# A change to a kernel

A Trainium2 kernel in raw Bass. Each change is traced through the code before it is run; then its result is given, and at the end why.

## The inputs

From the reference program:

~~~python
kernel_name = 'mk_hybrid_d2_jaxref_r8_948e2f'
~~~

The reference program's inputs, by name, type and shape:

~~~text
L0_attn_a_x: float32 [2, 1024, 128]
L0_attn_a_query_proj: float32 [16, 64, 128]
L0_attn_a_key_proj: float32 [128, 64]
L0_attn_a_value_proj: float32 [128, 64]
L0_attn_a_output_proj: float32 [128, 16, 64]
L0_attn_b_w_q: float32 [16, 64, 128]
L0_attn_b_w_k: float32 [16, 64, 128]
L0_attn_b_w_v: float32 [16, 64, 128]
L0_attn_b_w_o: float32 [128, 1024]
L0_ffn_weight: float32 [128, 128]
L0_ffn_bias: float32 [128]
L1_attn_a_Wq: float32 [128, 16, 64]
L1_attn_a_Wkv_down: float32 [128, 32]
L1_attn_a_Wk_up: float32 [32, 16, 64]
L1_attn_a_Wv_up: float32 [32, 16, 64]
L1_attn_a_Wout: float32 [16, 64, 128]
L1_attn_b_Q_w: float32 [16, 128, 64]
L1_attn_b_Q_b: float32 [16, 64]
L1_attn_b_K_w: float32 [16, 128, 64]
L1_attn_b_K_b: float32 [16, 64]
L1_attn_b_V_w: float32 [16, 128, 64]
L1_attn_b_V_b: float32 [16, 64]
L1_attn_b_O_w: float32 [16, 64, 128]
L1_attn_b_O_b: float32 [128]
L1_ffn_router: float32 [128, 8]
L1_ffn_experts_gate: float32 [8, 128, 64]
L1_ffn_experts_up: float32 [8, 128, 64]
L1_ffn_experts_down: float32 [8, 64, 128]
L1_ffn_shared_gate: float32 [128, 128]
L1_ffn_shared_up: float32 [128, 128]
L1_ffn_shared_down: float32 [128, 128]
~~~

## The kernel

This version passes the check below. Parts that the changes do not touch are left out, as marked.

~~~python
import numpy as np
import concourse.bass as bass
from concourse import mybir
# ... lines 4 to 9 stand in the diff
AX = mybir.AxisListType
B, S, D = 2, 1024, 128
T = B * S
P = 128
TILES = T // P
BANK = 512
GROUPS = T // BANK
TPG = BANK // P
H, HD = 16, 64
PAIRS = H // 2
LATENT = 32
EXPERTS, ED = 8, 64
CHUNKS = EXPERTS * ED // P + 1
QB = 32
NQ = D // QB
FP6_MAX = 7.5
EPS = 1e-5
# ... lines 27 to 37 stand in the diff
    with ExitStack() as ctx:
        def sem(name):
            semaphores.append(nc.alloc_semaphore(name=name))
            return semaphores[-1]
        yield ctx, sem
    nc.clear_and_free_semaphores(semaphores)
# ... lines 44 to 53 stand in the diff
        x_in, w_in = sem("x_in"), sem("w_in")
        zeroed, consts = sem("zeroed"), sem("consts")
        vchain, wq_ready, wt_done, latent_mm = sem("vchain0"), sem("wq_ready"), sem("wt_done"), sem("latent_mm")
# ... lines 57 to 75 stand in the diff
            sp.dma_start(m.router[:], dram["router"]).then_inc(x_in, 16)
            sp.dma_start(m.gate[:], dram["gate"]).then_inc(x_in, 16)
            sp.dma_start(m.up[:], dram["up"]).then_inc(x_in, 16)
# ... lines 79 to 85 stand in the diff
        @block.gpsimd
        def _(pool):
            pool.memset(m.ident[:], 0.0).then_inc(zeroed, 1)
            pool.memset(m.ident16[:], 0.0).then_inc(zeroed, 1)
            pool.memset(m.causal[:], 0.0).then_inc(zeroed, 1)
# ... lines 91 to 94 left out
            pool.memset(wo_eff, 0.0).then_inc(consts, 1)
# ... lines 96 to 103 left out
            pool.affine_select(out=m.spread[:], in_=m.spread[:], compare_op=ALU.is_ge, fill=0.0, base=0,
                               pattern=[[1, EXPERTS * ED]], channel_multiplier=-ED).then_inc(consts, 1)
            pool.wait_ge(consts, 6)
            pool.affine_select(out=m.spread[:], in_=m.spread[:], compare_op=ALU.is_ge, fill=0.0, base=ED - 1,
                               pattern=[[-1, EXPERTS * ED]], channel_multiplier=ED).then_inc(consts, 1)
        @block.vector
        def _(dve):
# ... lines 111 to 120 stand in the diff
            for h in range(H):
                last = nc.tensor.matmul(m.ps[:, 0, h * LATENT:(h + 1) * LATENT], wq_t[:, h, :], k_up_t[:, h, :],
                                        start=True, stop=True)
            last.then_inc(latent_mm, 1)
            for h in range(H):
                rows, bank, at = HD * (h % 2), 1 + h // 8, (h // 2) % 4 * D
# ... lines 127 to 129 left out
            pe.wait_ge(wq_ready, 1)
            pe.wait_ge(consts, 3)
            nc.tensor.transpose(m.ps[:, 4, 0:P], wdeq[:], m.ident[:]).then_inc(wt_done, 1)
        @block.scalar
        def _(act):
            act.wait_ge(latent_mm, 1)
            for e in range(2):
                act.activation(wq_eff[:, :, :, e, :],
                               m.ps[:, 0, :].rearrange("p (n h c) -> p n h c", h=2, c=LATENT), ACT.Copy)\
                    .then_inc(latent_copied, 1)
            act.wait_ge(latent_mm, 2)
            act.wait_ge(consts, 7)
            for rows in (slice(0, LATENT), slice(HD, HD + LATENT)):
                act.activation(wo_eff[rows], m.ps[rows, 1:3, :].rearrange("p b (n c) -> p (b n) c", c=D), ACT.Copy)\
# ... lines 144 to 203 stand in the diff
                    for t in range(TPG):
# ... lines 205 to 253 stand in the diff
            return new_sem(f"{name}_{tag}")
        w_in = [sem("w_in0"), sem("w_in1")]
        kv_in = sem("kv_in")
        shared_mm, shared_high, shared_low = sem("shared_mm"), sem("shared_high"), sem("shared_low")
        wo_in = sem("wo_in")
# ... lines 259 to 263 left out
        split = sem("split")
# ... lines 265 to 267 left out
        inverted = sem("inverted")
        weighing = sem("weighing")
        weighed = sem("weighed")
        turned = [sem("turned0"), sem("turned1")]
        copied = [sem("copied0"), sem("copied1")]
        mixed = sem("mixed")
# ... lines 274 to 276 left out
        valued = sem("valued")
        valued_out = sem("valued_out")
        score = [m.ps[:, 0:2, :].rearrange("p b c -> p (b c)"), m.ps[:, 2:4, :].rearrange("p b c -> p (b c)")]
        turned_ps, mix, small = (m.ps[:, 4, :], m.ps[:, 5, :]), m.ps[:, 6, :], m.ps[:, 7, :]
# ... lines 281 to 289 stand in the diff
            tile = (r // 8) * TPG + r % 4
            return r // 8, (r // 4) % 2, r % 4, tile, (tile + 1 if causal else S // P)
        def tiles_of(r):
            return row(r)[4]
        def groups(r):
            tiles = tiles_of(r)
# ... lines 296 to 314 left out
        def _(sp):
            def load(slot, n):
                sp.dma_start(a.q_w[:, slot, :], w["wq"][n].rearrange("n p c -> p (n c)")).then_inc(w_in[slot], 16)
# ... lines 318 to 342 left out
            def n0(n):
# ... lines 344 to 361 left out
        def _(pe):
            def scores(h, r):
                _, head, _, tile, tiles = row(r)
                batch, at = key_at(h, head)
                if r == 0:
                    pe.wait_ge(split, per_half * h.i + per_half)
                    if not shared:
                        pe.wait_ge(doubled, 64 * h.i)
                pe.wait_ge(exped, ROWS * h.i + r - 1)
                out, queries = score[r % 2], q[:, h.parity, head, tile * P:(tile + 1) * P]
                for lo in range(0, tiles * P, BANK):
                    hi = min(lo + BANK, tiles * P)
                    diagonal = causal and hi == tiles * P
                    last = nc.tensor.matmul(out[:, lo:hi], queries, k_hi[:, batch, at, lo:hi], start=True,
                                            stop=latent and not diagonal)
                    if not latent:
                        last = nc.tensor.matmul(out[:, lo:hi], queries, k_lo[:, batch, at, lo:hi], start=False,
                                                stop=not diagonal)
                    if diagonal:
                        last = nc.tensor.matmul(out[:, hi - P:hi], m.ident16[:], m.causal[:], start=False, stop=True)
                last.then_inc(scored, 1)
            def turn(h, r):
                pe.wait_ge(weighed, ROWS * h.i + r + 1)
                for bank, ks in groups(r).items():
# ... lines 386 to 392 stand in the diff
                for k in ks:
                    if k == 0:
                        for bank in range(2):
                            pe.wait_ge(copied[bank], nth(bank, h.i, 8 * s + 8))
                        if not shared:
                            pe.wait_ge(valued_out, 2 * h.i + 2)
                        pe.wait_ge(mixed_out, 2 * h.i + s)
                    lo = max(0, k - s * TPG) * P if causal else 0
                    for head in range(2):
                        last = nc.tensor.matmul(mix[HD * head:HD * head + HD, lo:BANK],
                                                v[:, h.parity, k, value_columns(head)], p_t[:, s, head, k, lo:BANK],
                                                start=k == 0, stop=k == key_tiles - 1, skip_group_check=True)
                    if k == key_tiles - 1:
                        last.then_inc(mixed, 1)
            def push(h, piece):
                kind, c = pieces[piece]
                weights = (a.k_w if kind else a.q_w)[:, h.parity, :]
                if piece == 0:
                    pe.wait_ge(w_in[h.parity], loads * h.n + loads)
                    pe.wait_ge(added, 2 * (h.i - 2) + 3)
                else:
                    pe.wait_ge(split, per_half * h.i + piece)
                at = h.parity * S + c * BANK
                nc.tensor.matmul(small, weights, m.xn_t[:, at:at + BANK], start=True, stop=True).then_inc(pushed, 1)
            def project_out(h, s, last=False):
                pe.wait_ge(mixed_out, 2 * h.i + s + 1)
                if s == 1 and last:
                    pe.wait_ge(added, 2 * h.i + 3)
                elif s == 1:
                    pe.wait_ge(split, per_half * (h.i + 2) + per_half)
                elif shared:
                    pe.wait_ge(added, 2 * h.i + 2)
                else:
                    pe.wait_ge(valued_out, 2 * (h.i + 1) + 2)
                nc.tensor.matmul(small, a.o_w[:], a.mixed_sb[:], start=True, stop=True).then_inc(projected, 1)
# ... lines 428 to 430 left out
            def values(h, part):
                if part == 0:
                    pe.wait_ge(added, 2 * (h.i - 2) + 4)
                else:
                    pe.wait_ge(valued_out, 2 * h.i + 1)
                for t in range(TPG):
                    at = h.parity * S + part * BANK + t * P
                    last = nc.tensor.matmul(small[:, t * P:(t + 1) * P], m.xn_t[:, at:at + P],
                                            a.v_w[:, h.parity, :], start=True, stop=True)
                last.then_inc(valued, 1)
# ... lines 441 to 460 stand in the diff
                for b in range(B):
                    for c in range(S // BANK):
                        i, at = 2 * b + c, b * S + c * BANK
                        nc.tensor.matmul(m.ps[:, i, :], a.k_w[:, 0, 0:P], m.xn_t[:, at:at + BANK],
                                         start=True, stop=True).then_inc(shared_mm, 1)
                for b in range(B):
                    for t in range(S // P):
                        at = b * S + t * P
# ... lines 469 to 479 left out
            if not shared:
                for part in range(2):
                    pe.wait_ge(split, per_half + 1 + part)
                    for t in range(TPG):
                        at = part * BANK + t * P
# ... lines 485 to 497 left out
        SCALE = HD ** -0.5
        def parts(h, piece):
# ... lines 500 to 509 left out
        def _(act):
            def round_high(h, piece, src=small, first=False):
                kind = pieces[piece][0]
                if not first:
                    act.wait_ge(scored, ROWS * (h.i - 1))
                act.wait_ge(shifted if biased else pushed, per_half * h.i + piece + 1)
                for rows, _, high, _ in parts(h, piece):
                    last = act.activation(place(high[0], rows, high[1]), (full if biased else src)[rows, :],
                                          ACT.Copy, scale=1.0 if biased or kind else SCALE)
                last.then_inc(rounded, 1)
# ... lines 520 to 530 stand in the diff
                if 0 in groups(r):
                    ks = groups(r)[0]
                    act.wait_ge(turned[0], nth(0, h.i, r) + 1)
                    act.wait_ge(mixed, 2 * h.i + 1 + s)
                    act.activation(p_t[:, s, head, ks[0]:ks[-1] + 1, slot * P:(slot + 1) * P],
                                   turned_ps[0][:, 0:len(ks) * P].rearrange("p (k c) -> p k c", c=P), ACT.Copy)\
                        .then_inc(copied[0], 1)
            def mix_out(h, s):
                act.wait_ge(mixed, 2 * h.i + s + 3)
                act.wait_ge(projected, 2 * h.i + s + 2)
                act.activation(a.mixed_sb[:], mix, ACT.Identity, bias=a.v_bias[:, 0:1]).then_inc(mixed_out, 1)
            def values_out(h, part):
                act.wait_ge(valued, 2 * h.i + part + 1)
                act.wait_ge(mixed, 2 * (h.i - 2) + 4)
                act.activation(v[:, h.parity, part * TPG:(part + 1) * TPG, :],
                               small.rearrange("p (t c) -> p t c", c=P), ACT.Copy).then_inc(valued_out, 1)
# ... lines 547 to 564 stand in the diff
                    for c in range(S // BANK):
                        i, cols = 2 * b + c, slice(c * BANK, (c + 1) * BANK)
                        act.wait_ge(shared_mm, i + 1)
                        act.activation(k_hi[:, b, 0, cols], m.ps[:, i, :], ACT.Copy).then_inc(shared_high, 1)
                for b in range(B):
                    act.wait_ge(valued, b + 1)
                    act.activation(v[:, b, :, 0:HD], m.ps[:, 4 + b, :].rearrange("p (t c) -> p t c", c=HD),
                                   ACT.Copy).then_inc(valued_out, 1)
            for i in range(per_half):
                round_high(Half(0, 0), i, m.ps[:, FIRST_BANKS[i], :], first=True)
            if not shared:
                for part in range(2):
                    act.wait_ge(valued, 2 + part + 1)
# ... lines 578 to 587 left out
        def _(dve):
            def low_part(h, piece, src=small):
                kind = pieces[piece][0]
                scale = 1.0 if kind else SCALE
                if biased:
                    if piece == 0:
                        dve.wait_ge(w_in[h.parity], loads * h.n + loads)
                    dve.wait_ge(pushed, per_half * h.i + piece + 1)
                    dve.wait_ge(split, per_half * h.i + piece)
                    column = a.qk_bias[:, h.parity, kind:kind + 1]
                    nc.vector.tensor_scalar(full[:], src, column, scale, ALU.add, ALU.mult).then_inc(shifted, 1)
                    dve.wait_ge(shifted, per_half * h.i + piece + 1)
                dve.wait_ge(rounded, per_half * h.i + piece + 1)
                for rows, others, high, low in parts(h, piece):
                    high_rows, dst = place(high[0], rows, high[1]).bitcast(F32), place(low[0], others, low[1])
                    if biased:
                        last = nc.vector.tensor_tensor(dst, full[rows, :], high_rows, ALU.subtract)
                    else:
                        last = nc.vector.scalar_tensor_tensor(dst, src[rows, :], scale, high_rows,
                                                              ALU.mult, ALU.subtract)
                last.then_inc(split, 1)
# ... lines 609 to 619 stand in the diff
                    ks = groups(r)[1]
                    dve.wait_ge(turned[1], nth(1, h.i, r) + 1)
                    dve.wait_ge(mixed, 2 * h.i + 1 + s)
                    nc.vector.tensor_copy(p_t[:, s, head, ks[0]:ks[-1] + 1, slot * P:(slot + 1) * P],
                                          turned_ps[1][:, 0:len(ks) * P].rearrange("p (k c) -> p k c", c=P))\
                        .then_inc(copied[1], 1)
            def add_out(h, s):
                dve.wait_ge(projected, 2 * h.i + s + 3)
                at = h.parity * S + s * BANK
                nc.vector.tensor_tensor(m.y_t[:, at:at + BANK], m.y_t[:, at:at + BANK], small, ALU.add)\
                    .then_inc(added, 1)
# ... lines 631 to 643 stand in the diff
                                    ALU.mult, ALU.add).then_inc(cleared, 1)
            if shared:
                for b in range(B):
                    for c in range(S // BANK):
                        i, cols = 2 * b + c, slice(c * BANK, (c + 1) * BANK)
                        dve.wait_ge(shared_high, i + 1)
                        for rows in (slice(32, 64), slice(96, P)) if latent else (slice(0, P),):
                            last = nc.vector.tensor_tensor((k_hi if latent else k_lo)[rows, b, 0, cols],
# ... lines 652 to 665 left out
        def _(pool):
            for one, count in ((scored, ROWS), (pushed, per_half), (shifted, per_half), (rounded, per_half),
# ... lines 668 to 670 left out
                pool.sem_inc(one, count)
            if not shared:
                pool.sem_inc(valued, 2)
                pool.sem_inc(valued_out, 2)
            def half(h, last):
                for r in range(ROWS):
# ... lines 677 to 684 stand in the diff
    def __init__(self, n, b):
        self.n, self.b, self.i, self.parity = n, b, HALVES * n + b + 1, b
    def before(self):
# ... lines 688 to 690 left out
    def next(self):
        return Half(self.n, 1) if self.b == 0 else Half(self.n + 1, 0)
def moe_phase(nc, m, tag):
    with phase(nc) as (ctx, new_sem):
        def sem(name):
            return new_sem(f"{name}_{tag}")
        def sb(name, shape):
            return ctx.enter_context(nc.sbuf_tensor(f"{name}_{tag}", shape, F32))
        routed, shifted, exped, weights_ready = sem("routed"), sem("shifted"), sem("exped"), sem("weights_ready")
        weights_turned, weights_out, vchain = sem("weights_turned"), sem("weights_out"), sem("vchain")
# ... lines 701 to 713 left out
        steps = [(g, c) for g in range(GROUPS) for c in range(CHUNKS)]
        shared = CHUNKS - 1
# ... lines 716 to 718 left out
        def _(pe):
# ... lines 720 to 773 left out
        def _(act):
# ... lines 775 to 791 left out
        def _(dve):
            link = chain(dve, vchain)
# ... lines 794 to 830 left out
def final_phase(nc, m, out):
    with phase(nc) as (ctx, sem):
        y_back, done, stored = (sem(n) for n in ("y_back_out", "done_out", "stored_out"))
        block = ctx.enter_context(nc.Block())
        @block.tensor
        def _(pe):
            for g in range(GROUPS):
                for t in range(TPG):
                    at = g * BANK + t * P
# ... lines 840 to 842 left out
        def _(dve):
            for g in range(GROUPS):
                tiles = slice(g * TPG, (g + 1) * TPG)
# ... lines 846 to 849 left out
        def _(sp):
            for g in range(GROUPS):
                tiles = slice(g * TPG, (g + 1) * TPG)
                sp.wait_ge(done, g + 1)
                sp.dma_start(out.rearrange("(t p) d -> p t d", p=P)[:, tiles, :], m.x[:, tiles, :])\
                    .then_inc(stored, 16)
            sp.wait_ge(stored, 16 * GROUPS)
class Buffers:
    pass
def build(nc, dram, out):
    with ExitStack() as ctx:
        def sb(name, shape, dt=F32):
            return ctx.enter_context(nc.sbuf_tensor(name, shape, dt))
        m, a = Buffers(), Buffers()
        m.ps = ctx.enter_context(nc.psum_tensor("ps", [P, 8, BANK], F32))
        m.x = sb("x", [P, TILES, D])
        m.xn_t = sb("xn_t", [P, T])
        m.y_t = sb("y_t", [P, T])
        m.ident, m.ident16 = sb("ident", [P, P]), sb("ident16", [P, P], BF16)
        m.causal = sb("causal", [P, P], BF16)
# ... lines 870 to 875 left out
        m.gate, m.up = sb("gate", [P, CHUNKS * P]), sb("up", [P, CHUNKS * P])
        m.down = sb("down", [P, CHUNKS, D])
        a.q_w, a.k_w = sb("q_w", [P, B, P]), sb("k_w", [P, B, P])
        a.v_w, a.o_w = sb("v_w", [P, B, P]), sb("o_w", [P, D])
        a.qk_bias, a.v_bias = sb("qk_bias", [P, B, 2]), sb("v_bias", [P, 1])
        a.q = sb("q", [P, B, 2, S], F32R)
# ... lines 882 to 910 stand in the diff
    return np.ascontiguousarray(np.asarray(w).reshape(PAIRS, 2, D, HD).transpose(0, 2, 1, 3).reshape(PAIRS, D, P))
def kernel(**inputs):
    import concourse.bacc as bacc
# ... lines 914 to 940 left out
    arrays, dram = {}, {}
    for name, value in laid.items():
        arrays[f"in_{name}"] = np.ascontiguousarray(value)
        dram[name] = nc.dram_tensor(f"in_{name}", value.shape, F32, kind="ExternalInput").ap()
    dram["wq_latent"] = nc.dram_tensor("wq_latent", (PAIRS, D, P), F32, kind="Internal").ap()
    dram["wo_latent"] = nc.dram_tensor("wo_latent", (PAIRS, P, D), F32, kind="Internal").ap()
# ... lines 947 to 950 left out
~~~

## The check

Each version is built for the chip and then run in the instruction-level simulator with its race detector on. The run must end, and the outputs must be finite and agree with the reference within bounds. A version can fail by a data race, a semaphore race, a deadlock, NaN or inf, wrong values, a read of memory that it has not written, or a refusal by the build. The simulator fills memory that was never written with NaN and refuses most reads of bytes that still belong to an earlier tile.

## Change 1, to the kernel above

~~~diff
--- before.py
+++ after.py
@@ -4,6 +4,7 @@
 from contextlib import ExitStack, contextmanager
 F32 = mybir.dt.float32
 F32R = mybir.dt.float32r
+I32 = mybir.dt.int32
 BF16 = mybir.dt.bfloat16
 ALU = mybir.AluOpType
 ACT = mybir.ActivationFunctionType
@@ -27,11 +28,26 @@
 MASKED = -1e30
 ROWS = 16
 FIRST_BANKS = (0, 1, 2, 3, 4, 5)
+RING = 4
 LAG = 3
-PUSH_ROWS = (3, 5, 7, 9)
-SET1_ROW, SET0_ROW = LAG, 8 + LAG
-SET0 = {True: ([0], [1], [2], [3], []), False: ([0], [1, 2], [3, 4], [5, 6], [7])}
 HALVES = B
+class Plan:
+    def __init__(self, push, values, out, mix1, mix0, mixed, order="sktm", act="xhcev", dve="mialc"):
+        self.push = push
+        self.values = values
+        self.out = out
+        self.mix1 = mix1
+        self.mix0 = mix0
+        self.mixed = mixed
+        self.act = act
+        self.dve = dve
+        self.order = order
+PLANS = {
+    "a0": Plan((3, 5), (), (1, 12), (3, 3, 4, 5, 6, 7, 8, 9), (11, 12, 12, 13, 13, 14, 14, 15), (0, 10)),
+    "a1": Plan((3, 5, 7, 9), (13, 14), (1, 12), (3, 3, 4, 5, 6, 7, 8, 9), (11, 12, 13, 14), (0, 10)),
+    "a2": Plan((3, 5), (), (1, 12), (3, 3, 4, 5, 6, 7, 8, 9), (11, 12, 13, 14), (0, 10)),
+    "a3": Plan((3, 5, 7, 9), (13, 14), (1, 12), (3, 3, 4, 5, 6, 7, 8, 9), (11, 12, 13, 14), (0, 10)),
+}
 @contextmanager
 def phase(nc):
     semaphores = []
@@ -44,10 +60,11 @@
     nc.all_engine_barrier()
 def chain(engine, sem):
     count = [0]
-    def link(ins):
+    def link(ins, behind=0):
         count[0] += 1
         ins.then_inc(sem, 1)
-        engine.wait_ge(sem, count[0])
+        if count[0] > behind:
+            engine.wait_ge(sem, count[0] - behind)
     return link
 def setup_phase(nc, m, a, dram):
     with phase(nc) as (ctx, sem):
@@ -57,19 +74,20 @@
         latent_in, latent_copied, latent_stored = sem("latent_in"), sem("latent_copied"), sem("latent_stored")
         wfp = ctx.enter_context(nc.sbuf_tensor("wfp", [P, D], F32))
         wdeq = ctx.enter_context(nc.sbuf_tensor("wdeq", [P, D], F32))
-        wq_t = ctx.enter_context(nc.sbuf_tensor("wq_t", [HD, H, D], F32))
-        k_up_t = ctx.enter_context(nc.sbuf_tensor("k_up_t", [HD, H, LATENT], F32))
-        v_up_t = ctx.enter_context(nc.sbuf_tensor("v_up_t", [HD, H, LATENT], F32))
-        w_out = ctx.enter_context(nc.sbuf_tensor("w_out", [HD, H, D], F32))
-        wq_eff = m.scratch[:, 1024:2048].rearrange("p (n h e c) -> p n h e c", h=2, e=2, c=LATENT)
-        wo_eff = m.scratch[:, 2048:3072].rearrange("p (n c) -> p n c", c=D)
-        tmp = [m.scratch[:, n * D:(n + 1) * D] for n in range(5)], quant_scales(nc, ctx, "w", NQ)
+        at, latent_weights = 2048, []
+        for width in (D, LATENT, LATENT, D):
+            latent_weights.append(m.scratch[0:HD, at:at + H * width].rearrange("p (h c) -> p h c", c=width))
+            at += H * width
+        wq_t, k_up_t, v_up_t, w_out = latent_weights
+        wq_eff = m.scratch[:, 0:1024].rearrange("p (n h e c) -> p n h e c", h=2, e=2, c=LATENT)
+        wo_eff = m.scratch[:, 1024:2048].rearrange("p (n c) -> p n c", c=D)
+        buffers = quant_buffers(nc, ctx, m, "w", at, NQ)
         block = ctx.enter_context(nc.Block())
         @block.sync
         def _(sp):
             sp.dma_start(wfp[:], dram["ffn_w"]).then_inc(w_in, 16)
             for dst, src in ((wq_t, "wq_t"), (k_up_t, "k_up_t"), (v_up_t, "v_up_t"), (w_out, "w_out")):
-                sp.dma_start(dst[:], dram[src]).then_inc(latent_in, 16)
+                sp.dma_start(dst, dram[src]).then_inc(latent_in, 16)
             sp.dma_start(m.x[:], dram["x"].rearrange("(t p) d -> p t d", p=P)).then_inc(x_in, 16)
             sp.dma_start(m.ffn_bias[:], dram["ffn_b4"]).then_inc(x_in, 16)
             sp.dma_start(m.o_bias[:], dram["o_bias"]).then_inc(x_in, 16)
@@ -79,7 +97,7 @@
             sp.dma_start(m.down[:], dram["down"]).then_inc(x_in, 16)
             sp.wait_ge(latent_copied, 4)
             sp.dma_start(dram["wq_latent"].rearrange("n p c -> p n c"),
-                         m.scratch[:, 1024:2048].rearrange("p (n c) -> p n c", c=P)).then_inc(latent_stored, 16)
+                         m.scratch[:, 0:1024].rearrange("p (n c) -> p n c", c=P)).then_inc(latent_stored, 16)
             sp.dma_start(dram["wo_latent"].rearrange("n p c -> p n c"), wo_eff).then_inc(latent_stored, 16)
             sp.wait_ge(latent_stored, 2 * 16)
             sp.wait_ge(x_in, 7 * 16)
@@ -111,10 +129,10 @@
             link = chain(dve, vchain)
             nc.vector.memset(a.p_t[:, 1], 0.0)
             nc.vector.memset(a.v[:, 1], 0.0)
-            nc.vector.memset(a.p[:, 1:4], 0.0)
+            nc.vector.memset(a.p[:], 0.0)
             nc.vector.memset(a.total[:], 1.0)
             dve.wait_ge(w_in, 16)
-            quantise(nc, link, tmp, wfp[:], wdeq[:], NQ, wq_ready)
+            quantise(nc, link, buffers, [(wfp[:], wdeq[:], 0)], NQ, wq_ready)
         @block.tensor
         def _(pe):
             pe.wait_ge(latent_in, 64)
@@ -144,60 +162,71 @@
                     .then_inc(latent_copied, 1)
             act.wait_ge(wt_done, 1)
             nc.scalar.activation(m.ffn_wt[:], m.ps[:, 4, 0:P], ACT.Copy)
-def quant_scales(nc, ctx, tag, blocks):
-    return [ctx.enter_context(nc.sbuf_tensor(f"scale{n}_{tag}", [P, blocks], F32)) for n in range(2)]
-def quantise(nc, link, buffers, src, out, blocks, ready):
-    (y, step, fine, z, up), (scale, inverse) = buffers
+def quant_buffers(nc, ctx, m, tag, at, blocks):
+    width = blocks * QB
+    return ([m.scratch[:, at + 2 * n * width:at + 2 * (n + 1) * width].rearrange("p (h c) -> p h c", h=2)
+             for n in range(4)],
+            [ctx.enter_context(nc.sbuf_tensor(f"scale{n}_{tag}", [P, 2, blocks], F32)) for n in range(2)])
+def quantise(nc, link, buffers, parts, blocks, ready):
     v = nc.vector
+    big = 1.5 * 2.0 ** 20
     def split(a):
         return a.rearrange("p (b q) -> p b q", q=QB)
-    def wide(a):
-        return a[:, :].unsqueeze(2).to_broadcast([P, blocks, QB])
-    link(v.tensor_reduce(scale[:], split(src), AX.X, ALU.max, apply_absolute_value=True))
-    link(v.tensor_scalar(scale[:], scale[:], 1.0 / FP6_MAX, 1e-30, ALU.mult, ALU.max))
-    link(v.reciprocal(inverse[:], scale[:]))
-    link(v.tensor_tensor(split(y), split(src), wide(inverse), ALU.mult))
-    link(v.tensor_tensor(z, y, y, ALU.mult))
-    v.tensor_scalar(fine, z, 4.0, None, ALU.is_ge)
-    link(v.tensor_scalar(step, z, 16.0, None, ALU.is_ge))
-    link(v.scalar_tensor_tensor(step, step, 2.0, fine, ALU.mult, ALU.add))
-    link(v.tensor_scalar(fine, step, 1.0, 1.5 * 2.0 ** 20, ALU.add, ALU.mult))
-    link(v.tensor_scalar(step, step, 1.0, 0.0625, ALU.add, ALU.mult))
-    link(v.tensor_tensor(z, y, fine, ALU.add))
-    link(v.tensor_tensor(z, z, fine, ALU.subtract))
-    link(v.tensor_tensor(up, z, y, ALU.subtract))
-    link(v.tensor_tensor(up, up, step, ALU.is_ge))
-    link(v.tensor_tensor(up, up, step, ALU.mult))
-    link(v.scalar_tensor_tensor(z, up, -2.0, z, ALU.mult, ALU.add))
-    v.tensor_tensor(split(out), split(z), wide(scale), ALU.mult).then_inc(ready, 1)
-def norm_phase(nc, m, tag, add, quant):
+    def steps(part):
+        src, out, half = part
+        (y, power, z, up), (scale, inverse) = ([b[:, half, :] for b in some] for some in buffers)
+        def wide(a):
+            return a.unsqueeze(2).to_broadcast([P, blocks, QB])
+        return (lambda: v.tensor_reduce(scale, split(src), AX.X, ALU.max, apply_absolute_value=True),
+                lambda: v.tensor_scalar(scale, scale, 1.0 / FP6_MAX, 1e-30, ALU.mult, ALU.max),
+                lambda: v.reciprocal(inverse, scale),
+                lambda: v.tensor_tensor(split(y), split(src), wide(inverse), ALU.mult),
+                lambda: v.tensor_scalar(power.bitcast(I32), y.bitcast(I32), 0x7F800000, None, ALU.bitwise_and),
+                lambda: v.tensor_scalar(power, power, 1.0, None, ALU.max),
+                lambda: v.scalar_tensor_tensor(z, power, big, y, ALU.mult, ALU.add),
+                lambda: v.scalar_tensor_tensor(z, power, -big, z, ALU.mult, ALU.add),
+                lambda: v.tensor_tensor(y, z, y, ALU.subtract),
+                lambda: v.scalar_tensor_tensor(up, power, 1 / 16, y, ALU.mult, ALU.is_le),
+                lambda: v.tensor_tensor(up, up, power, ALU.mult),
+                lambda: v.scalar_tensor_tensor(z, up, -1 / 8, z, ALU.mult, ALU.add),
+                lambda: v.tensor_tensor(split(out), split(z), wide(scale), ALU.mult))
+    *most, last = zip(*(steps(part) for part in parts))
+    for step in most:
+        for one in step:
+            link(one(), behind=len(parts) - 1)
+    for one in last:
+        one().then_inc(ready, 1)
+def norm_phase(nc, m, tag, add, linear=False):
     with phase(nc) as (ctx, new_sem):
         def sem(name):
             return new_sem(f"{name}_{tag}")
         y_back, var_ready, std_ready, normed, turned = (sem(n) for n in
                                                         ("y_back", "var_ready", "std_ready", "normed", "turned"))
-        vchain, deq, copied, linear = sem("vchain"), sem("deq"), sem("copied"), sem("linear")
+        vchain, quantised, copied, product = sem("vchain"), sem("quantised"), sem("copied"), sem("product")
         stats = ctx.enter_context(nc.sbuf_tensor(f"stats_{tag}", [P, TILES, 6], F32))
         mv = ctx.enter_context(nc.sbuf_tensor(f"mv_{tag}", [P, TILES, 2], F32))
         var = ctx.enter_context(nc.sbuf_tensor(f"var_{tag}", [P, TILES], F32))
         rstd = ctx.enter_context(nc.sbuf_tensor(f"rstd_{tag}", [P, TILES], F32))
         xn = m.scratch[:, 0:T].rearrange("p (t d) -> p t d", d=D)
-        tmp = [m.scratch[:, n * T:(n + 1) * T] for n in range(1, 6)], quant_scales(nc, ctx, tag, TILES * NQ)
+        buffers = quant_buffers(nc, ctx, m, tag, T, TPG * NQ)
         block = ctx.enter_context(nc.Block())
         @block.tensor
         def _(pe):
+            def turn(ready, n):
+                for g in range(GROUPS):
+                    pe.wait_ge(ready, n * GROUPS + g + 1)
+                    for t in range(TPG):
+                        last = nc.tensor.transpose(m.ps[:, 4 + g, t * P:(t + 1) * P], xn[:, g * TPG + t, :],
+                                                   m.ident[:])
+                    last.then_inc(turned, 1)
             if add:
                 for g in range(GROUPS):
                     for t in range(TPG):
                         at = g * BANK + t * P
                         last = nc.tensor.transpose(m.ps[:, g, t * P:(t + 1) * P], m.y_t[:, at:at + P], m.ident[:])
                     last.then_inc(y_back, 1)
-            for g in range(GROUPS):
-                pe.wait_ge(deq if quant else normed, 1 if quant else g + 1)
-                for t in range(TPG):
-                    last = nc.tensor.transpose(m.ps[:, 4 + g, t * P:(t + 1) * P], xn[:, g * TPG + t, :], m.ident[:])
-                last.then_inc(turned, 1)
-            if quant:
+            if linear:
+                turn(quantised, 0)
                 for g in range(GROUPS):
                     pe.wait_ge(copied, g + 1)
                     nc.tensor.matmul(m.ps[:, g, :], m.ones_row[:], m.ffn_bias[:], start=True, stop=False)
@@ -205,49 +234,53 @@
                         at = g * BANK + t * P
                         last = nc.tensor.matmul(m.ps[:, g, t * P:(t + 1) * P], m.xn_t[:, at:at + P], m.ffn_wt[:],
                                                 start=False, stop=t == TPG - 1)
-                    last.then_inc(linear, 1)
+                    last.then_inc(product, 1)
+            turn(normed, int(linear))
         @block.vector
         def _(dve):
             link = chain(dve, vchain)
-            for g in range(GROUPS):
-                tiles = slice(g * TPG, (g + 1) * TPG)
-                if add:
-                    dve.wait_ge(y_back, g + 1)
-                    link(nc.vector.tensor_tensor(m.x[:, tiles, :], m.x[:, tiles, :],
-                                                 m.ps[:, g, :].rearrange("p (t d) -> p t d", d=D), ALU.add))
-                for t in range(g * TPG, (g + 1) * TPG):
-                    last = nc.vector.bn_stats(stats[:, t, :], m.x[:, t, :])
+            def add_and_measure(ready, n):
+                for g in range(GROUPS):
+                    tiles = slice(g * TPG, (g + 1) * TPG)
+                    if ready:
+                        dve.wait_ge(ready, g + 1)
+                        link(nc.vector.tensor_tensor(m.x[:, tiles, :], m.x[:, tiles, :],
+                                                     m.ps[:, g, :].rearrange("p (t d) -> p t d", d=D), ALU.add))
+                    for t in range(g * TPG, (g + 1) * TPG):
+                        last = nc.vector.bn_stats(stats[:, t, :], m.x[:, t, :])
                 link(last)
-            for t in range(TILES):
-                last = nc.vector.bn_aggr(mv[:, t, :], stats[:, t, :])
-            link(last)
-            nc.vector.tensor_scalar(var[:], mv[:, :, 1], EPS, None, ALU.add).then_inc(var_ready, 1)
-            dve.wait_ge(std_ready, 1)
-            link(nc.vector.reciprocal(rstd[:], var[:]))
-            for g in range(GROUPS):
+                for t in range(TILES):
+                    last = nc.vector.bn_aggr(mv[:, t, :], stats[:, t, :])
+                link(last)
+                nc.vector.tensor_scalar(var[:], mv[:, :, 1], EPS, None, ALU.add).then_inc(var_ready, 1)
+                dve.wait_ge(std_ready, n + 1)
+                link(nc.vector.reciprocal(rstd[:], var[:]))
+            def normalise(g):
                 for t in range(g * TPG, (g + 1) * TPG):
                     last = nc.vector.tensor_scalar(xn[:, t, :], m.x[:, t, :], mv[:, t, 0:1], rstd[:, t:t + 1],
                                                    ALU.subtract, ALU.mult)
-                if quant:
-                    link(last)
-                else:
-                    last.then_inc(normed, 1)
-            if quant:
-                flat = m.scratch[:, 0:T]
-                quantise(nc, link, tmp, flat, flat, TILES * NQ, deq)
-                for g in range(GROUPS):
-                    tiles = slice(g * TPG, (g + 1) * TPG)
-                    dve.wait_ge(linear, g + 1)
-                    nc.vector.tensor_tensor(m.x[:, tiles, :], m.x[:, tiles, :],
-                                            m.ps[:, g, :].rearrange("p (t d) -> p t d", d=D), ALU.add)
+                last.then_inc(normed, 1)
+            add_and_measure(y_back if add else None, 0)
+            if linear:
+                for g in range(0, GROUPS, 2):
+                    normalise(g)
+                    normalise(g + 1)
+                    dve.wait_ge(normed, g + 2)
+                    flat = [m.scratch[:, i * BANK:(i + 1) * BANK] for i in (g, g + 1)]
+                    quantise(nc, link, buffers, [(one, one, half) for half, one in enumerate(flat)], TPG * NQ,
+                             quantised)
+                add_and_measure(product, 1)
+            for g in range(GROUPS):
+                normalise(g)
         @block.scalar
         def _(act):
-            act.wait_ge(var_ready, 1)
-            nc.scalar.activation(var[:], var[:], ACT.Sqrt).then_inc(std_ready, 1)
-            for g in range(GROUPS):
-                act.wait_ge(turned, g + 1)
-                nc.scalar.activation(m.xn_t[:, g * BANK:(g + 1) * BANK], m.ps[:, 4 + g, :], ACT.Copy)\
-                    .then_inc(copied, 1)
+            for n in range(1 + linear):
+                act.wait_ge(var_ready, n + 1)
+                nc.scalar.activation(var[:], var[:], ACT.Sqrt).then_inc(std_ready, 1)
+                for g in range(GROUPS):
+                    act.wait_ge(turned, n * GROUPS + g + 1)
+                    nc.scalar.activation(m.xn_t[:, g * BANK:(g + 1) * BANK], m.ps[:, 4 + g, :], ACT.Copy)\
+                        .then_inc(copied, 1)
 def attention_phase(nc, m, a, tag, w, causal, biased=False, shared=False, latent=False):
     with phase(nc) as (ctx, new_sem):
         def sem(name):
@@ -281,9 +314,10 @@
         q, k_hi, k_lo, v, p, p_t, full = a.q, a.k_hi, a.k_lo, a.v, a.p, a.p_t, a.full
         pieces = [(kind, c) for kind in ((0,) if shared else (1, 0)) for c in range(S // BANK)]
         per_half = len(pieces)
-        pushes = dict(zip(PUSH_ROWS, range(per_half)))
-        values_at = {} if shared else {13: 0, 14: 1}
-        out_at = {1: 0, 12: 1}
+        plan = PLANS[tag]
+        pushes = {row: piece for piece, row in enumerate(plan.push)}
+        values_at = {row: part for part, row in enumerate(plan.values)}
+        out_at = {row: s for s, row in enumerate(plan.out)}
         loads = 16 * (1 if shared else 3 + biased)
         late_loads = 16 * (1 + biased)
         def row(r):
@@ -386,7 +420,7 @@
                     pe.wait_ge(copied[bank], nth(bank, h.i, r))
                     for at, k in enumerate(ks):
                         last = nc.tensor.transpose(turned_ps[bank][:, at * P:(at + 1) * P],
-                                                   p[:, r % 4, k * P:(k + 1) * P], m.ident[:])
+                                                   p[:, r % RING, k * P:(k + 1) * P], m.ident[:])
                     last.then_inc(turned[bank], 1)
             def mix_tiles(h, s, ks):
                 key_tiles = (s + 1) * TPG if causal else S // P
@@ -441,20 +475,25 @@
             def half(h, last):
                 before = h.before()
                 for r in range(ROWS):
-                    scores(h, r)
-                    if r in out_at:
-                        if r == 1 and h.b == 1:
-                            pe.wait_ge(wo_in, late_loads * h.n + late_loads)
-                        project_out(before, out_at[r], last)
-                    if r in pushes and not last:
-                        push(h.next(), pushes[r])
-                    if r in values_at and not last:
-                        values(h.next(), values_at[r])
-                    turn(*((h, r - LAG) if r >= LAG else (before, ROWS + r - LAG)))
-                    if SET1_ROW <= r < SET0_ROW:
-                        mix_tiles(before, 1, [r - SET1_ROW])
-                    elif r >= SET0_ROW:
-                        mix_tiles(h, 0, SET0[causal][r - SET0_ROW])
+                    for step in plan.order:
+                        if step == "s":
+                            scores(h, r)
+                        elif step == "k":
+                            tasks(h, before, r, last)
+                        elif step == "t":
+                            turn(*((h, r - LAG) if r >= LAG else (before, ROWS + r - LAG)))
+                        else:
+                            mix_tiles(before, 1, [k for k, at in enumerate(plan.mix1) if at == r])
+                            mix_tiles(h, 0, [k for k, at in enumerate(plan.mix0) if at == r])
+            def tasks(h, before, r, last):
+                if r in out_at:
+                    if out_at[r] == 0 and h.b == 1:
+                        pe.wait_ge(wo_in, late_loads * h.n + late_loads)
+                    project_out(before, out_at[r], last)
+                if r in pushes and not last:
+                    push(h.next(), pushes[r])
+                if r in values_at and not last:
+                    values(h.next(), values_at[r])
             pe.wait_ge(cleared, 3)
             if shared:
                 pe.wait_ge(kv_in, 32)
@@ -520,11 +559,11 @@
             def exps(h, r):
                 width = tiles_of(r) * P
                 act.wait_ge(maxed, ROWS * h.i + r + 1)
-                of, past = (h.i, r - 4) if r >= 4 else (h.i - 1, r + ROWS - 4)
+                of, past = (h.i, r - RING) if r >= RING else (h.i - 1, r + ROWS - RING)
                 for bank in groups(past):
                     act.wait_ge(turned[bank], nth(bank, of, past) + 1)
-                act.activation(p[:, r % 4, 0:width], score[r % 2][:, 0:width], ACT.Exp,
-                               bias=a.neg_max[:, r % 4:r % 4 + 1], accum_out=a.total[:, r % 4:r % 4 + 1])\
+                act.activation(p[:, r % RING, 0:width], score[r % 2][:, 0:width], ACT.Exp,
+                               bias=a.neg_max[:, r % RING:r % RING + 1], accum_out=a.total[:, r % RING:r % RING + 1])\
                     .then_inc(exped, 1)
             def copy_turned(h, r):
                 s, head, slot, _, _ = row(r)
@@ -547,18 +586,23 @@
             def half(h, last):
                 before = h.before()
                 for r in range(ROWS):
-                    if r == 0:
-                        if biased and h.b == 1:
-                            act.wait_ge(wo_in, late_loads * h.n + late_loads)
-                        mix_out(before, 0)
-                    if r == SET0_ROW:
-                        mix_out(before, 1)
-                    if r in pushes and not last:
-                        round_high(h.next(), pushes[r])
-                    copy_turned(*((h, r - LAG) if r >= LAG else (before, ROWS + r - LAG)))
-                    exps(h, r)
-                    if r in values_at and not last:
-                        values_out(h.next(), values_at[r])
+                    for step in plan.act:
+                        if step == "x":
+                            if r == plan.mixed[0]:
+                                if biased and h.b == 1:
+                                    act.wait_ge(wo_in, late_loads * h.n + late_loads)
+                                mix_out(before, 0)
+                            if r == plan.mixed[1]:
+                                mix_out(before, 1)
+                        elif step == "h":
+                            if r in pushes and not last:
+                                round_high(h.next(), pushes[r])
+                        elif step == "c":
+                            copy_turned(*((h, r - LAG) if r >= LAG else (before, ROWS + r - LAG)))
+                        elif step == "e":
+                            exps(h, r)
+                        elif r in values_at and not last:
+                            values_out(h.next(), values_at[r])
             act.wait_ge(cleared, 3)
             if shared:
                 for b in range(B):
@@ -609,11 +653,11 @@
             def row_max(h, r):
                 width = tiles_of(r) * P
                 dve.wait_ge(scored, ROWS * h.i + r + 1)
-                nc.vector.tensor_reduce(a.neg_max[:, r % 4:r % 4 + 1], score[r % 2][:, 0:width], AX.X, ALU.max,
+                nc.vector.tensor_reduce(a.neg_max[:, r % RING:r % RING + 1], score[r % 2][:, 0:width], AX.X, ALU.max,
                                         negate=True).then_inc(maxed, 1)
             def invert(h, r):
                 dve.wait_ge(exped, ROWS * h.i + r + 1)
-                nc.vector.reciprocal(a.inverse[:, r % 4:r % 4 + 1], a.total[:, r % 4:r % 4 + 1]).then_inc(inverted, 1)
+                nc.vector.reciprocal(a.inverse[:, r % RING:r % RING + 1], a.total[:, r % RING:r % RING + 1]).then_inc(inverted, 1)
             def copy_turned(h, r):
                 s, head, slot, _, _ = row(r)
                 if 1 in groups(r):
@@ -631,13 +675,19 @@
             def half(h, last):
                 before = h.before()
                 for r in range(ROWS):
-                    row_max(h, r)
-                    invert(*((h, r - 1) if r >= 1 else (before, ROWS - 1)))
-                    if r in out_at:
-                        add_out(before, out_at[r])
-                    if r in pushes and not last:
-                        low_part(h.next(), pushes[r])
-                    copy_turned(*((h, r - LAG) if r >= LAG else (before, ROWS + r - LAG)))
+                    for step in plan.dve:
+                        if step == "m":
+                            row_max(h, r)
+                        elif step == "i":
+                            invert(*((h, r - 1) if r >= 1 else (before, ROWS - 1)))
+                        elif step == "a":
+                            if r in out_at:
+                                add_out(before, out_at[r])
+                        elif step == "l":
+                            if r in pushes and not last:
+                                low_part(h.next(), pushes[r])
+                        else:
+                            copy_turned(*((h, r - LAG) if r >= LAG else (before, ROWS + r - LAG)))
             nc.vector.memset(a.o_w[:], 0.0).then_inc(cleared, 1)
             nc.vector.memset(a.v_bias[:], 0.0).then_inc(cleared, 1)
             nc.vector.tensor_scalar(m.y_t[:], m.xn_t[:], 0.0, (m.o_bias if biased else m.no_bias)[:, 0:1],
@@ -677,8 +727,8 @@
                     width = tiles_of(r) * P
                     pool.wait_ge(inverted, ROWS * h.i + r + 1)
                     pool.sem_inc(weighing, 1)
-                    nc.gpsimd.tensor_scalar(p[:, r % 4, 0:width], p[:, r % 4, 0:width],
-                                            a.inverse[:, r % 4:r % 4 + 1], 1.0, ALU.mult, ALU.mult)\
+                    nc.gpsimd.tensor_scalar(p[:, r % RING, 0:width], p[:, r % RING, 0:width],
+                                            a.inverse[:, r % RING:r % RING + 1], 1.0, ALU.mult, ALU.mult)\
                         .then_inc(weighed, 1)
             turns(pool, half)
 class Half:
@@ -882,29 +932,27 @@
         a.k_hi, a.k_lo = sb("k_hi", [P, B, 2, S], F32R), sb("k_lo", [P, B, 2, S], F32R)
         a.full = sb("full", [P, BANK])
         a.v = sb("v", [P, B, S // P, P])
-        a.p = sb("p", [P, 4, S])
+        a.p = sb("p", [P, RING, S])
         a.p_t = sb("p_t", [P, 2, 2, S // P, BANK])
         a.mixed_sb = sb("mixed_sb", [P, BANK])
-        a.neg_max, a.total, a.inverse = sb("neg_max", [P, 4]), sb("total", [P, 4]), sb("inverse", [P, 4])
+        a.neg_max, a.total, a.inverse = (sb(name, [P, RING]) for name in ("neg_max", "total", "inverse"))
         m.scratch = a.p_t[:].rearrange("p s h k c -> p (s h k c)")
         setup_phase(nc, m, a, dram)
         def attention(tag, names, **how):
             attention_phase(nc, m, a, tag, {k: dram[d] for k, d in names.items()}, **how)
-        norm_phase(nc, m, "n0", add=False, quant=False)
+        norm_phase(nc, m, "n0", add=False)
         attention("a0", dict(wq="wq0", wk="wk0", wv="wv0", wo="wo0"), causal=False, shared=True)
-        norm_phase(nc, m, "n1", add=True, quant=True)
-        norm_phase(nc, m, "n2", add=False, quant=False)
+        norm_phase(nc, m, "n1", add=True, linear=True)
         attention("a1", dict(wq="wq1", wk="wk1", wv="wv1", wo="wo1"), causal=True)
-        norm_phase(nc, m, "n3", add=True, quant=True)
-        norm_phase(nc, m, "n4", add=False, quant=False)
+        norm_phase(nc, m, "n2", add=True, linear=True)
         attention("a2", dict(wq="wq_latent", wk="kv_down4", wv="kv_down2", wo="wo_latent"), causal=True,
                   shared=True, latent=True)
-        norm_phase(nc, m, "n5", add=True, quant=False)
+        norm_phase(nc, m, "n3", add=True)
         moe_phase(nc, m, "m0")
-        norm_phase(nc, m, "n6", add=True, quant=False)
+        norm_phase(nc, m, "n4", add=True)
         attention("a3", dict(wq="wq3", wk="wk3", wv="wv3", wo="wo3", qk_bias="qk_bias", v_bias="v_bias"),
                   causal=True, biased=True)
-        norm_phase(nc, m, "n7", add=True, quant=False)
+        norm_phase(nc, m, "n5", add=True)
         moe_phase(nc, m, "m1")
         final_phase(nc, m, out)
 def pairs(w):
~~~

### Trace

1. The hunks, in order.
 - `I32` alias: a new dtype name.
 - Constants: `RING = 4`, class `Plan`, `PLANS` for a0 to a3. `PUSH_ROWS`, `SET1_ROW`, `SET0_ROW` and `SET0` are removed.
 - `chain.link` gains `behind`.
 - Setup: the latent weights, `wq_eff`, `wo_eff` and the quantise temporaries move inside `m.scratch`; DVE clears all of `a.p`.
 - `quantise`: a new algorithm of 13 steps over several `parts`, with 4 buffers and 2 scale tensors, each with two halves.
 - `norm_phase`: the linear product and a second normalisation go into one phase; semaphores `quantised`, `product`, `normed`, `turned`, `var_ready`.
 - Attention: rows and order of steps on PE, ACT and DVE come from the plan; `% 4` becomes `% RING`.
 - `build`: the norm calls are merged and retagged.

2. Setup memory. `m.scratch` has 2·2·8·512 = 16384 columns. `wq_eff` takes 0–1024 and `wo_eff` 1024–2048. The four weights start at 2048 with 2048, 512, 512 and 2048 columns, ending at 7168. The buffers have `width` = 4·32 = 128, so four of 256 columns run 7168–8192. Does `memset(a.p_t[:, 1], 0.0)` touch them? It starts at column 8192, so there is no overlap. The weights are loaded by DMA and PE waits `latent_in` 64. The store of `wq_eff` reads 0–1024, matching its new place.

3. Norm memory. `xn` is 0–2048. The buffers have width 16·32 = 512; four of 1024 columns run 2048–6144. This stays inside the scratch and no longer reaches `p_t[:, 1]`.

4. The arithmetic of `quantise`. For |y| ≤ 7.5 the masked exponent, clamped to at least 1, gives 1, 2 or 4. The old `fine` was (step+1)·1.5·2^20 with step 0, 1 or 3, the same factors. The tie test was `up >= step` with step/16 and is now `power/16 <= z - y`. The correction was −2·(step/16) and is now −power/8. The values are equal. The mask 0x7F800000 is 255·2^23, exact in fp32, and the AND runs between I32 views, raw bits as the Trainium skill (DVE: scalar operands) has it. No wrong value arises here.

5. The chain with one part (setup). `behind` = 0, so each `link` waits for its own instruction. The last multiply reads `z` after its completion. This closes.

6. The chain with two parts (norm, `linear`). `behind=len(parts) - 1` = 1. Take `vchain` relative to the start of a pair, with earlier links all counted.
 - Step 1: part 0 is count 1, wait ≥ 0; part 1 is count 2, wait ≥ 1.
 - Step 2: part 0 reads count 1's result, already awaited. After it, wait ≥ 2; part 1 then reads count 2's result, awaited.
 - Step 7, in the middle: part 0 is count 13, wait ≥ 12; part 1 is count 14, needs 12, awaited; then wait ≥ 13.
 - Step 12, the last in `most`: part 0 writes `z` half 0 as count 23, wait ≥ 22; part 1 writes `z` half 1 as count 24, wait ≥ 23.

7. What follows step 12? `for one in last: one().then_inc(ready, 1)`. There is no `link` there. The first trip reads `z` half 0, count 23, which was awaited. The second trip reads `split(z)` of half 1, written by count 24. The latest wait on DVE is ≥ 23. In the body, the wait that covers part 1 always came from part 0's `link` of the following step; here part 0's following instruction increments `quantised` and waits for nothing. Is `quantised` awaited on DVE in between? No, only PE waits on it.

8. Does queue order cover this read? DVE issues in order, but the Trainium skill's VectorE page says the drain does not make a same-engine read-after-write safe, and wants a semaphore. The page also measures that one intervening DVE op removed the stale read, and `last[0]` is such an op. So silicon might return right values; but no semaphore orders the write of `z` half 1 before its read. The code itself awaits its own increments on DVE elsewhere, as in `dve.wait_ge(shifted, ...)` after the `shifted` increment. A detector that goes by waits reports this pair. It occurs first in n1, at g = 0, on every schedule.

9. Reuse between pairs. At g = 2, `dve.wait_ge(normed, 4)` follows instructions issued after the previous `last`; completion on the strict-FIFO DVE covers the old reads of `z` and `scale`. This closes.

10. Norm handshakes. `quantised` reaches 1 and 2 in the first pair, 3 and 4 in the second; PE waits g+1. `normed` reaches 4, then 8; `turn(normed, 1)` waits 5 to 8. ACT's second pass waits `var_ready` 2, which DVE gives after consuming all `product`, so `xn_t` is not overwritten while PE reads it. Banks 4–7 are rewritten after PE waited `copied` 4. These close. `link(last)` after all 16 `bn_stats` covers the earlier ones by FIFO completion.

11. Attention plans. `mix0` gives the old rows. `mix1` (3,3,4,…,9) puts k = 1 at row 3 and k = 7 at row 9; the k = 0 wait on `copied` already covers the whole set, which ACT and DVE copy by their row 2. `mix_out(before, 1)` moves from ACT row 11 to 10 and needs `mixed` from PE row 9 and `projected` from PE row 1. PE rows up to 9 need nothing from ACT row 10, so there is no cycle. The step orders `sktm`, `xhcev` and `mialc` equal the old sequences. The tags a0–a3 exist in `PLANS`.

12. Weighing. Memory, arithmetic, handshakes and plans close. The one open access is the final multiply of part 1, reading `z` half 1 with only count 23 of 24 awaited. The forecast is a data race on SBUF in n1, with the reservation that an ordering model accepting one intervening DVE op would let it through.

Verdict before the run: it fails with a data race (chance of passing: 27 in 100).

### Result

The version failed with a data race.

~~~text
RaceCondition: Single-core race (core 0)
READ(p_t) without proper synchronization with prior op WRITE(p_t) which is DVE instruction #1014, but this READ is only synchronized with DVE instructions through #1013.
Prior Instruction I-3627 : DVE TensorScalarPtr wait:S[vchain_n1]>=29 out=[dt.float32@p_t_set+4608:[[16384, 128], [1, 512]]] in=[dt.float32@p_t_set+5632:[[16384, 128], [1, 512]], -0.125, dt.float32@p_t_set+4608:[[16384, 128], [1, 512]]] op0=AluOpType.mult reverse0=False op1=AluOpType.add reverse1=False apply_transpose=False is_tensor_scalar_addr=False is_scalar_tensor_tensor=True is_tensor_tensor_scan=False negate_second_output=False  update:S[vchain_n1]++1
Current Instruction I-3630 : DVE TensorTensor out=[dt.float32@p_t_set+512:[[16384, 128], [1, 512]]] in=[dt.float32@p_t_set+4608:[[16384, 128], [1, 512]], dt.float32@scale0_n1_set+16:[[32, 128], [1, 16], [0, 32]]] op=AluOpType.mult  update:S[quantised_n1]++1
~~~

## Trying a fix

Trace step 7 found this: I-3627 is part 1's step 12 in n1, writing `z` half 1 at column 4608; I-3630 is its final multiply, reading there. `vchain_n1` is awaited to 30, the write makes 31. The repair must await it before `last`; only `most` needs a drained tail.

~~~diff
--- before.py
+++ after.py
@@ -194,5 +194,5 @@
     for step in most:
         for one in step:
-            link(one(), behind=len(parts) - 1)
+            link(one(), behind=0 if one is most[-1][-1] else len(parts) - 1)
     for one in last:
         one().then_inc(ready, 1)
~~~

The final link of `most` now waits for its own count, 31 in n1's first pair, so both final multiplies find `z` complete. Every other wait, including the staggered ones, stays as it was, no count changes, and setup's single part already used 0. The wait needs only an instruction already issued, so it cannot deadlock. The remaining risk is a later fault in the second normalisation or in plans a1 to a3, which this failure hid. Chance of passing: 88 in 100.

The patched version passed the check.

The run confirms that waiting for the final count before `last` removes the report, and that no further fault stops the simulated check; the patched version was not run on a chip. The write now comes before its read by a wait, so it is a cure. The wait is needed only before part 1's final multiply, not before all of `last`; as placed, part 0's final multiply also waits for part 1's step 12, whose result it does not read. The printed code shows no other place to mend.

## Why change 1 failed

The deciding rule is that DVE queue order alone is no promise that a write is visible to a later read, and this check asks for a semaphore wait. The Trainium skill's VectorE page has the first half; the check's message shows the second. Before the change, `link` waited on its own increment before the final multiply.

On a chip, harm is unlikely (not run): part 0's multiply lies between, and the page measured that one intervening DVE op removed the stale read in its cases. The code promises nothing there.

The trace in hindsight. Steps 6 and 7 decided it and hold. Their relative counts 24 and 23 become 31 and 30 with the 7 earlier `vchain` increments of n1: four adds, two `link(last)` and one reciprocal. One wording is false: step 4 writes `step/16` after giving step as 0, 1 or 3, whereas the old code had (step+1)·0.0625, that is power/16; its conclusion that the values are equal holds. Step 12's reservation, whether an ordering model would accept one intervening DVE op, is settled: this detector does not. The result says nothing of the chip. The patched version leaves the plans, handshakes and arithmetic of steps 4, 10 and 11 unaltered, so they pass this check. Step 11 was the least complete, since `nth` and several attention lines are left out.

To carry over. When a same-engine chain on DVE is relaxed to wait one increment behind for interleaved parts, check the exit: an unlinked instruction after the loop that reads the last part's result needs a wait that covers the final count, or an explicit drain, before it, since the lag leaves that part's write uncovered.
